# A change to a kernel

A Trainium2 kernel in raw Bass. Each change is traced through the code before it is run; then its result is given, and at the end why.

## The inputs

From the reference program:

~~~python
kernel_name = 'mk_adj_preln_d4_adj_r2_8f47ef'
~~~

The reference program's inputs, by name, type and shape:

~~~text
x: float32 [16, 512, 128]
adj: float32 [512, 512]
L0_gnn_W1: float32 [256, 128]
L0_gnn_b1: float32 [256]
L0_gnn_g1: float32 [256]
L0_gnn_be1: float32 [256]
L0_gnn_W2: float32 [128, 256]
L0_gnn_b2: float32 [128]
L0_gnn_g2: float32 [128]
L0_gnn_be2: float32 [128]
L1_gnn_Wg0: float32 [128, 128]
L1_gnn_bg0: float32 [128]
L1_gnn_Wg1: float32 [128, 128]
L1_gnn_bg1: float32 [128]
L1_gnn_Wih: float32 [4, 512, 128]
L1_gnn_Whh: float32 [4, 512, 128]
L1_gnn_bih: float32 [4, 512]
L1_gnn_bhh: float32 [4, 512]
L2_gnn_alpha_train: float32 [512]
L2_gnn_w: float32 [128, 128]
L2_gnn_d: float32 [128]
L2_gnn_fc_in_w: float32 [128, 128]
L2_gnn_fc_in_b: float32 [128]
L3_gnn_W1: float32 [128, 256]
L3_gnn_W2: float32 [256, 512]
L3_gnn_W3: float32 [512, 128]
~~~

## The kernel

This version passes the check below. Parts that the changes do not touch are left out, as marked.

~~~python
import numpy as np
STAGES = 9
def graph_stack_kernel(nc, d):
    import concourse.bass as bass
    from concourse import mybir
    from concourse.alu_op_type import AluOpType as ALU
    from contextlib import ExitStack, contextmanager
    from math import comb
    ACT = mybir.ActivationFunctionType
    AX = mybir.AxisListType
    f32, f32r = mybir.dt.float32, mybir.dt.float32r
    B, N, D = d["x"].shape
    P = 128
    NT = N // P
    C1 = d["L0_gnn_W1"].shape[0] // P
# ... lines 16 to 20 left out
    STEPS = 8
    DT = 1.0 / STEPS
    PAIRS = B // 2
    QUADS = B // 4
# ... lines 25 to 32 left out
    def as_f32(ap):
        return ap.bitcast(f32)
    def products(out, w, m, first, last):
        nc.tensor.matmul(out, w[0], m[0], start=first, stop=False)
        nc.tensor.matmul(out, w[0], m[1], start=False, stop=False)
        return nc.tensor.matmul(out, w[1], m[0], start=False, stop=last)
    with ExitStack() as top:
        def sb(ctx, name, shape, dt=f32):
            return ctx.enter_context(nc.sbuf_tensor(name, shape, dt))
# ... lines 42 to 45 left out
        def sem(ctx, name):
            in_stage.append(nc.alloc_semaphore(name=name, num=windows[0][len(in_stage)]))
            return in_stage[-1]
# ... lines 49 to 55 left out
        bank = [top.enter_context(nc.psum_tensor(f"bank{i}", [P, 512], f32)) for i in range(8)]
# ... lines 57 to 80 left out
        def wait_apart(eng, semaphore, value):
            eng.wait_ge(semaphore, value)
            for engine, passed in s_passed:
                if engine is eng:
                    eng.sem_inc(passed, 1)
# ... lines 86 to 108 left out
        def ln_rstd(dve, ln, q):
# ... lines 110 to 115 left out
            nc.vector.scalar_tensor_tensor(out=shift[:], in0=mv[:, :, :, 0], scalar=-1.0, in1=rstd[:],
                                           op0=ALU.mult, op1=ALU.mult).then_inc(ln.rstd_ready, 1)
# ... lines 118 to 125 left out
        def ln_split(eng, ln, s, q, used=None, used_at=None):
# ... lines 127 to 131 left out
            eng.tensor_tensor(HN[s][1][:], XN[s][:], as_f32(HN[s][0][:]), ALU.subtract).then_inc(ln.ready[s], 1)
# ... lines 133 to 136 left out
        def ln_first_stats(dve, ln):
            for s in range(2):
                dve.sem_inc(ln.ready[s], 1)
# ... lines 140 to 143 left out
        def ln_taken(eng, ln):
# ... lines 145 to 150 left out
            for semaphore, n in counts:
                eng.sem_inc(semaphore, n)
# ... lines 153 to 179 left out
        W2T = sb2(l0, "W2T", [P, C1, D])
        H1 = sb(l0, "H1", [P, C1, B, N])
# ... lines 182 to 190 left out
        with stage() as c:
# ... lines 192 to 218 left out
            s_hi = sem(c, "weight_hi_ready")
            s_lo = sem(c, "weight_lo_ready")
# ... lines 221 to 239 left out
            def _(sp):
                def load_x(q):
                    return sp.dma_start(X[:, 4 * q:4 * q + 4], d["x"][4 * q:4 * q + 4].rearrange("b (t p) f -> p b t f", p=P))
                sp.dma_start(A, d["adj"].rearrange("(t p) n -> p t n", p=P)).then_inc(s_A, 16)
                load_x(0).then_inc(s_x0, 16)
                srcs = {"bih": d["L1_gnn_bih"], "bhh": d["L1_gnn_bhh"]}
                for name in ("bih", "bhh"):
                    a, n = rows[name]
                    sp.dma_start(vrows[a:a + n, :], srcs[name].rearrange("l (g p) -> (l g) p", p=P)).then_inc(s_vec, 16)
                for name, key in (("b1", "L0_gnn_b1"), ("g1", "L0_gnn_g1"), ("be1", "L0_gnn_be1"), ("b2", "L0_gnn_b2"),
                                  ("g2", "L0_gnn_g2"), ("be2", "L0_gnn_be2"), ("bg1", "L1_gnn_bg1"),
                                  ("alpha", "L2_gnn_alpha_train"), ("d", "L2_gnn_d"), ("fcb", "L2_gnn_fc_in_b")):
                    a, n = rows[name]
                    sp.dma_start(vrows[a:a + n, :], d[key].rearrange("(r p) -> r p", p=P)).then_inc(s_vec, 16)
                sp.dma_start(wih, d["L1_gnn_Wih"].rearrange("l (g p) k -> p l g k", p=P)).then_inc(s_lw, 16)
                sp.dma_start(whh, d["L1_gnn_Whh"].rearrange("l (g p) k -> p l g k", p=P)).then_inc(s_lw, 16)
                for q in range(1, QUADS):
                    load_x(q).then_inc(s_x, 16)
                sp.dma_start(adj[:], d["adj"].rearrange("(t p) n -> p t n", p=P)).then_inc(s_x, 16)
                sp.dma_start(w_n[:], d["L2_gnn_w"]).then_inc(s_x, 16)
                sp.dma_start(fc_n[:], d["L2_gnn_fc_in_w"]).then_inc(s_x, 16)
            @block.scalar
            def _(act):
# ... lines 263 to 282 left out
                for j, (tiles, dst) in enumerate(w_jobs):
                    act.wait_ge(s_tr, j + 1)
                    nc.scalar.activation(dst[0], bank[4 + j % W_BANKS][:, 0:P * len(tiles)], ACT.Copy).then_inc(s_hi, 1)
            @block.gpsimd
            def _(pool):
                nc.gpsimd.memset(ident[:], 0.0).then_inc(s_const, 1)
                nc.gpsimd.memset(ones[:], 1.0).then_inc(s_const, 1)
                nc.gpsimd.memset(eps_col[:], EPS).then_inc(s_const, 1)
                pool.wait_ge(s_const, 3)
                nc.gpsimd.affine_select(out=ident[:], in_=ident[:], compare_op=ALU.not_equal, fill=1.0, base=0,
                                        pattern=[[-1, P]], channel_multiplier=1).then_inc(s_const, 1)
            @block.tensor
            def _(pe):
# ... lines 296 to 318 left out
                for j, (tiles, dst) in enumerate(w_jobs):
                    if j == 3:
                        pe.wait_ge(s_vecs, 1)
                    if j >= W_BANKS:
                        pe.wait_ge(s_lo, j - W_BANKS + 1)
# ... lines 324 to 327 left out
            def _(dve):
# ... lines 329 to 331 left out
                nc.vector.tensor_reduce(rowsum[:], A, AX.X, ALU.add).then_inc(s_sum, 1)
# ... lines 333 to 336 left out
                nc.vector.tensor_reduce(diag[:], diag_blocks[:], AX.X, ALU.add).then_inc(s_sum, 1)
                for u in range(NT):
                    dve.wait_ge(s_AThi, u + 1)
                    nc.vector.tensor_reduce(colsum[:, u:u + 1], bank[u][:], AX.X, ALU.add).then_inc(s_sum, 1)
                dve.wait_ge(s_sum, 3 + NT)
                nc.vector.scalar_tensor_tensor(out=deg[:], in0=rowsum[:], scalar=1.0, in1=colsum[:],
                                               op0=ALU.add, op1=ALU.add).then_inc(s_sum, 1)
                dve.wait_ge(s_sum, 4 + NT)
                nc.vector.tensor_tensor(deg[:], deg[:], diag[:], ALU.subtract).then_inc(s_deg, 1)
                for u in range(NT):
                    dve.wait_ge(s_AThi, u + 1)
                    nc.vector.tensor_tensor(AT[1][:, u], bank[u][:], as_f32(AT[0][:, u]), ALU.subtract).then_inc(s_ATlo, 1)
# ... lines 349 to 357 left out
                for t in range(NT):
                    nc.vector.tensor_scalar(A[:, t], A[:, t], dinv[:, t:t + 1], None, ALU.mult).then_inc(s_scaled, 1)
# ... lines 360 to 364 left out
                nc.vector.tensor_tensor(lstm_bias[:], vec[:, a:a + 4 * SKIPS], vec[:, b:b + 4 * SKIPS], ALU.add).then_inc(s_vecs, 1)
# ... lines 366 to 369 left out
                nc.vector.tensor_scalar(bias_g1[:], bank[5][:], col("bg1"), None, ALU.mult).then_inc(s_bc, 1)
# ... lines 371 to 377 left out
                for j, (tiles, dst) in enumerate(w_jobs):
                    dve.wait_ge(s_hi, j + 1)
                    nc.vector.tensor_tensor(dst[1], bank[4 + j % W_BANKS][:, 0:P * len(tiles)], as_f32(dst[0]),
                                            ALU.subtract).then_inc(s_lo, 1)
                ln_first_split(dve, ln)
                dve.wait_ge(s_x, 16 * (QUADS + 2))
        if STAGES >= 1:
            with stage() as c:
# ... lines 386 to 396 left out
                def _(pe):
                    def agg(q, s):
                        pe.wait_ge(ln.ready[s], q + 2)
                        aggregate(bank[s][:], HN[s], AhT).then_inc(s_agg, 1)
                    def pair(q, first, left):
                        for s in range(2):
                            b = 2 * q + s
                            pe.wait_ge(s_alo, b + 1)
                            for h in range(C1):
                                pe.wait_ge(s_h1, C1 * b + h + 1)
                                products(bank[2 + 2 * s + h][:], (W1T[0][:, h * P:(h + 1) * P], W1T[1][:, h * P:(h + 1) * P]),
                                         (AG[s][0][:], AG[s][1][:]), True, True).then_inc(s_w1, 1)
                            if left:
                                agg(q + 1, s)
                    agg(0, 0)
                    agg(0, 1)
                    all_pairs(pe, pair)
                @block.scalar
                def _(act):
# ... lines 416 to 418 left out
                    def h1(q, s):
                        b = 2 * q + s
                        for h in range(C1):
                            wait_apart(act, s_w1, C1 * b + h + 1)
                            out = H1[:, h, bass.ds(b, 1)].rearrange("p a n -> p (a n)")
# ... lines 424 to 437 left out
                    act.sem_inc(s_h1, FREE)
# ... lines 439 to 447 left out
                def _(pool):
                    ln_split_all(pool, ln, s_agg)
                @block.vector
                def _(dve):
                    def agg_lo(q, s):
                        dve.wait_ge(s_ahi, 2 * q + s + 1)
                        nc.vector.tensor_tensor(AG[s][1][:], bank[s][:], as_f32(AG[s][0][:]), ALU.subtract).then_inc(s_alo, 1)
                    def h1_stats(q, s):
                        b = 2 * q + s
                        for h in range(C1):
                            dve.wait_ge(s_h1, FREE + C1 * b + h + 1)
                            nc.vector.bn_stats(st1[:, h, bass.ds(b, 1)].rearrange("p a k -> p (a k)"),
                                               H1[:, h, bass.ds(b, 1)].rearrange("p a n -> p (a n)"))
# ... lines 461 to 471 left out
                    ln_taken(dve, ln)
                    ln_stats(dve, ln, 1)
                    ln_rstd(dve, ln, 1)
                    agg_lo(0, 0)
                    ln_stats(dve, ln, 2)
                    agg_lo(0, 1)
# ... lines 478 to 488 stand in the diff
                s_sc = sem(c, "bn1_scale_ready")
                s_y = sem(c, "bn1_applied")
                s_hi = sem(c, "bn1_hi_ready")
                s_lo = sem(c, "bn1_lo_ready")
                s_lo1 = sem(c, "bn1_lo_second_ready")
                s_w2 = sem(c, "w2_done")
                s_o = sem(c, "out2_ready")
                block = c.enter_context(nc.Block())
                @block.scalar
                def _(act):
# ... lines 499 to 525 stand in the diff
                        last = nc.vector.bn_aggr(bn[:, h], st1[:, h].rearrange("p b k -> p (b k)"))
                    last.then_inc(s_mv, 1)
                    dve.wait_ge(s_std, 1)
                    nc.vector.reciprocal(bn_rstd[:, 0:C1], bn_std[:, 0:C1]).then_inc(s_sc, 1)
                    dve.wait_ge(s_sc, 1)
                    g, be = rows["g1"][0], rows["be1"][0]
                    nc.vector.tensor_tensor(bn_scale[:, 0:C1], bn_rstd[:, 0:C1], vec[:, g:g + C1], ALU.mult).then_inc(s_sc, 1)
                    dve.wait_ge(s_sc, 2)
# ... lines 534 to 577 stand in the diff
                Y2 = [sb(c, f"Y2_{s}", [P, N]) for s in range(4)]
                s_mv = sem(c, "bn2_mv_ready")
                s_std = sem(c, "bn2_std_ready")
                s_sc = sem(c, "bn2_scale_ready")
                s_y = sem(c, "bn2_applied")
                s_t = sem(c, "bn2_transposed")
# ... lines 584 to 587 left out
                def _(act):
                    act.wait_ge(s_mv, 1)
                    nc.scalar.activation(bn_std[:, C1:C1 + 1], bn[:, C1, 1:2], ACT.Sqrt, bias=eps_col[:]).then_inc(s_std, 1)
                    act.wait_ge(s_sc, 4)
                    def normed(i):
                        for s in range(4):
                            b = 4 * i + s
                            wait_apart(act, s_t, b + 1)
                            nc.scalar.activation(Y2[s][:], H1[:, 0, bass.ds(b, 1)].rearrange("p a n -> p (a n)"), ACT.Identity,
                                                 bias=bn_shift[:, C1:C1 + 1], scale=bn_scale[:, C1:C1 + 1]).then_inc(s_y, 1)
                    with act.Fori(0, QUADS - 1) as i:
                        normed(i)
                    ln_std(act, ln, 0)
                    normed(QUADS - 1)
                    ln_apply(act, ln, 0, 0)
                    ln_apply(act, ln, 1, 0)
                @block.tensor
                def _(pe):
                    pe.sem_inc(s_t, 4)
                    with pe.Fori(0, QUADS) as i:
                        for s in range(4):
                            b = 4 * i + s
                            pe.wait_ge(s_y, b + 1)
                            pe.wait_ge(s_x, b + 1)
                            for t in range(NT):
                                last = nc.tensor.transpose(bank[s][:, t * P:(t + 1) * P], Y2[s][:, t * P:(t + 1) * P], ident[:])
                            last.then_inc(s_t, 1)
                @block.vector
                def _(dve):
                    dve.sem_inc(s_x, 4)
# ... lines 618 to 621 left out
                    nc.vector.tensor_tensor(bn_scale[:, C1:C1 + 1], bn_rstd[:, C1:C1 + 1], col("g2"), ALU.mult).then_inc(s_sc, 1)
                    dve.wait_ge(s_sc, 2)
                    nc.vector.tensor_tensor(bn_shift[:, C1:C1 + 1], bn[:, C1, 0:1], bn_scale[:, C1:C1 + 1], ALU.mult).then_inc(s_sc, 1)
                    dve.wait_ge(s_sc, 3)
                    nc.vector.tensor_tensor(bn_shift[:, C1:C1 + 1], col("be2"), bn_shift[:, C1:C1 + 1], ALU.subtract).then_inc(s_sc, 1)
                    def add(i):
                        for s in range(4):
                            b = 4 * i + s
                            dve.wait_ge(s_t, 4 + b + 1)
                            xb = X[:, bass.ds(b, 1)].rearrange("p a t f -> p (a t f)")
                            nc.vector.tensor_tensor(xb, bank[s][:], xb, ALU.add).then_inc(s_x, 1)
                    add(0)
                    dve.wait_ge(s_x, 4 + 2)
                    ln_first_stats(dve, ln)
                    add(1)
                    ln_rstd(dve, ln, 0)
                    with dve.Fori(0, QUADS - 2) as i:
                        add(i + 2)
                    ln_first_split(dve, ln)
        l0.close()
        if STAGES >= 2:
            H = sb2(l1, "H", [P, B, N])
            with stage() as c:
                AG = [sb2(c, f"AG1_{s}", [P, N]) for s in range(2)]
# ... lines 646 to 665 left out
                def _(pe):
# ... lines 667 to 678 left out
                    def wg1(q, s):
                        pe.wait_ge(s_a2lo, 2 * q + s + 1)
                        pe.wait_ge(s_t2, 2 * q + s + 1)
                        products(bank[6 + s][:], (Wg1[0][:], Wg1[1][:]), (AG2[s][0][:], AG2[s][1][:]), True, True).then_inc(s_g1, 1)
# ... lines 683 to 699 left out
                def _(act):
# ... lines 701 to 703 left out
                    def h1_hi(q, s):
                        act.wait_ge(s_t1, 2 * q + s + 1)
                        nc.scalar.activation(G1[s][0][:], T1[s][:], ACT.Relu).then_inc(s_h1hi, 1)
# ... lines 707 to 709 left out
                    def H_hi(q, s):
                        b = 2 * q + s
                        wait_apart(act, s_t2, 2 + b + 1)
                        nc.scalar.activation(H[0][:, bass.ds(b, 1)].rearrange("p a n -> p (a n)"), T2[s][:], ACT.Relu).then_inc(s_Hhi, 1)
# ... lines 714 to 743 left out
                def _(pool):
                    ln_split_all(pool, ln, s_a1)
                @block.vector
                def _(dve):
                    def agg1_lo(q, s):
                        dve.wait_ge(s_a1hi, 2 * q + s + 1)
                        nc.vector.tensor_tensor(AG[s][1][:], bank[s][:], as_f32(AG[s][0][:]), ALU.subtract).then_inc(s_a1lo, 1)
                    def t1(q, s):
                        dve.wait_ge(s_g0, 2 * q + s + 1)
                        nc.vector.tensor_tensor(T1[s][:].rearrange("p t f -> p (t f)"), bank[2 + s][:],
                                                bias_g0[:].rearrange("p t f -> p (t f)"), ALU.add).then_inc(s_t1, 1)
# ... lines 755 to 758 left out
                    def agg2_lo(q, s):
                        dve.wait_ge(s_a2hi, 2 * q + s + 1)
                        nc.vector.tensor_tensor(AG2[s][1][:], bank[4 + s][:], as_f32(AG2[s][0][:]), ALU.subtract).then_inc(s_a2lo, 1)
                    def t2(q, s):
                        dve.wait_ge(s_g1, 2 * q + s + 1)
                        nc.vector.tensor_tensor(T2[s][:], bank[6 + s][:], bias_g1[:], ALU.add).then_inc(s_t2, 1)
# ... lines 765 to 792 left out
                    dve.sem_inc(s_t2, 2)
# ... lines 794 to 842 left out
        if STAGES >= 3:
            with stage() as c:
# ... lines 845 to 884 left out
                def _(act):
# ... lines 886 to 901 left out
                    for s in range(2):
                        act.sem_inc(s_gate[s], 4)
# ... lines 904 to 906 left out
                def _(dve):
                    def new_cell(w, i, t, s):
                        done = 4 + w.gates(i, t)
                        c_, i_, f_, g_ = (v[:, 0:w.CC] for v in (cell[s], gate[s][I_], gate[s][F_], gate[s][G_]))
                        if t == 0:
                            dve.wait_ge(s_gate[s], done + 2)
                            nc.vector.tensor_tensor(c_, i_, g_, ALU.mult).then_inc(s_cell[s], 1)
                        else:
# ... lines 915 to 917 left out
                            nc.vector.tensor_tensor(inp[s][:, 0:w.CC], i_, g_, ALU.mult).then_inc(s_dve[s], 1)
                            dve.wait_ge(s_dve[s], w.sums0 + (w.p - 1) * i + t)
                            nc.vector.tensor_tensor(c_, c_, inp[s][:, 0:w.CC], ALU.add).then_inc(s_cell[s], 1)
                    def new_h(w, i, t, s):
                        dve.wait_ge(s_th[s], w.done(i, t) + 1)
                        nc.vector.tensor_tensor(hf[s][:, 0:w.CC], gate[s][O_][:, 0:w.CC], th[s][:, 0:w.CC], ALU.mult).then_inc(s_hf[s], 1)
                    def split_h(w, i, t, s):
                        hi, lo = (w.columns(H[part], i, t, s) if t == w.p - 1 else w.view(hs[s][part]) for part in range(2))
                        dve.wait_ge(s_hf[s], 2 * w.done(i, t) + 3)
                        nc.vector.tensor_copy(hi, w.view(hf[s])).then_inc(s_hf[s], 1)
                        dve.wait_ge(s_hf[s], 2 * w.done(i, t) + 4)
                        nc.vector.tensor_tensor(lo, w.view(hf[s]), as_f32(hi), ALU.subtract).then_inc(s_h[s], 1)
                    def turn(w, i):
                        for n, (t, s) in enumerate(w.steps):
                            step_before = prior(w, i, n)
                            place = 1 if w.p == 1 else 0 if t == 0 and s == 0 else 2
# ... lines 934 to 943 left out
                    for s in range(2):
                        dve.sem_inc(s_h[s], 1)
                        dve.sem_inc(s_hf[s], 2)
# ... lines 947 to 949 left out
        if STAGES >= 2:
            with stage() as c:
                SLOTS = 8
                BY_VECTOR = (0, 2, 5)
                Y = [sb(c, f"Yl1_{s}", [P, N]) for s in range(SLOTS)]
# ... lines 955 to 958 left out
                def join(eng, g, s):
                    b = SLOTS * g + s
                    eng.wait_ge(s_t, b + 1)
                    eng.tensor_tensor(Y[s][:], as_f32(H[0][:, bass.ds(b, 1)]).rearrange("p a n -> p (a n)"),
                                      as_f32(H[1][:, bass.ds(b, 1)]).rearrange("p a n -> p (a n)"), ALU.add).then_inc(s_y[s], 1)
                @block.gpsimd
                def _(pool):
                    with pool.Fori(0, B // SLOTS) as g:
                        for s in range(SLOTS):
                            if s not in BY_VECTOR:
                                join(nc.gpsimd, g, s)
                @block.tensor
                def _(pe):
                    pe.sem_inc(s_t, SLOTS)
                    with pe.Fori(0, B // SLOTS) as g:
                        for s in range(SLOTS):
                            b = SLOTS * g + s
                            pe.wait_ge(s_y[s], g + 1)
                            pe.wait_ge(s_x, b + 1)
                            for t in range(NT):
                                last = nc.tensor.transpose(bank[s][:, t * P:(t + 1) * P], Y[s][:, t * P:(t + 1) * P], ident[:])
                            last.then_inc(s_t, 1)
                @block.vector
                def _(dve):
                    def add(g, s):
                        b = SLOTS * g + s
                        dve.wait_ge(s_t, SLOTS + b + 1)
                        xb = X[:, bass.ds(b, 1)].rearrange("p a t f -> p (a t f)")
                        nc.vector.tensor_tensor(xb, bank[s][:], xb, ALU.add).then_inc(s_x, 1)
                    def batches(g, more):
                        for s in range(SLOTS):
                            add(g, s)
                            if s == 1:
                                join(nc.vector, g, 5)
                            if s == 3 and more:
                                join(nc.vector, g + 1, 0)
                            if s == 5 and more:
                                join(nc.vector, g + 1, 2)
                    dve.sem_inc(s_x, SLOTS)
                    join(nc.vector, 0, 0)
                    join(nc.vector, 0, 2)
                    with dve.Fori(0, B // SLOTS - 1) as g:
                        batches(g, True)
                    batches(B // SLOTS - 1, False)
        l1.close()
        KB = 3
        KI = (STEPS + KB) // KB
        assert KB * KI == STEPS + 1
        if STAGES >= 4:
            l2 = top.enter_context(ExitStack())
            PT = sb2(l2, "PT", [P, NT, N])
            P2T = sb2(l2, "P2T", [P, NT, N])
            P3T = sb2(l2, "P3T", [P, NT, N])
            Ms = sb2(l2, "Ms", [P, KB, KI, D])
            bias_w = sb(l2, "bias_w", [P, NT, KI, D])
            with stage() as c:
                Pn = sb(c, "Pn", [P, NT, N])
                Pns = sb2(c, "Pns", [P, NT, N])
                alpha_half = sb(c, "alpha_half", [P, NT])
                diag_col = sb(c, "diag_col", [P, NT])
                d_col = sb(c, "d_col", [P, 1])
                wT = sb(c, "wT", [P, D])
                wTd = sb(c, "wTd", [P, D])
                fcb_all = sb(c, "fcb_all", [P, P])
# ... lines 1023 to 1028 stand in the diff
                p2pair = sb(c, "p2pair", [P, NT, 2])
                s_sig = sem(c, "l2_alpha_ready")
                s_v = sem(c, "l2_columns_ready")
                s_Pn = sem(c, "P_rows_ready")
                s_wt = sem(c, "l2_w_transposed")
                s_wts = sem(c, "l2_w_columns_ready")
# ... lines 1035 to 1040 stand in the diff
                s_PTlo = sem(c, "PT_lo_ready")
                s_Pnhi = sem(c, "Pn_hi_ready")
                s_Pnlo = sem(c, "Pn_lo_ready")
                s_pow = sem(c, "P_power_tile_done")
                s_powhi = sem(c, "P_power_hi_ready")
                s_powlo = sem(c, "P_power_lo_ready")
                s_p1 = sem(c, "p1_ready")
                s_p2 = sem(c, "p2_done")
                s_mhi = sem(c, "M_hi_ready")
                s_b = sem(c, "bias_parts_ready")
                ln = LN(c, "first_l2")
                block = c.enter_context(nc.Block())
                def place(j):
# ... lines 1054 to 1059 stand in the diff
                    nc.scalar.activation(alpha_half[:], vec[:, a:a + NT], ACT.Sigmoid).then_inc(s_sig, 1)
                    act.wait_ge(s_Pn, NT + 1)
                    for t in range(NT):
                        nc.scalar.activation(Pns[0][:, t], Pn[:, t], ACT.Copy).then_inc(s_Pnhi, 1)
                    for u in range(NT):
                        act.wait_ge(s_PT, u + 1)
                        nc.scalar.activation(PT[0][:, u], bank[u][:], ACT.Copy).then_inc(s_PThi, 1)
                    ln_std(act, ln, 0)
                    for n in range(2 * NT):
                        act.wait_ge(s_pow, n + 1)
                        m, u = power(n)
                        nc.scalar.activation(m[0][:, u], bank[u][:], ACT.Copy).then_inc(s_powhi, 1)
                        if 1 <= n <= 2:
                            ln_apply(act, ln, n - 1, 0)
                    act.wait_ge(s_m, STEPS + 1)
                    nc.scalar.activation(Ms[0][:], M[:], ACT.Copy).then_inc(s_mhi, 1)
                @block.tensor
                def _(pe):
# ... lines 1078 to 1085 left out
                    for i in range(STEPS + 1):
                        pe.wait_ge(s_q, i + 1)
# ... lines 1088 to 1090 left out
                        nc.tensor.matmul(fr[:, 0:D], fc_n[:], Q[:, i], start=True, stop=True)
                        nc.tensor.matmul(fr[:, D:2 * D], fcb_all[:], Q[:, i], start=True, stop=True).then_inc(s_F, 1)
                        if 1 <= i < STEPS:
                            nc.tensor.matmul(bank[4][:, 0:D], Q[:, i], Q[:, 1], start=True, stop=True).then_inc(s_weff, 1)
                        if i >= 1:
# ... lines 1096 to 1110 left out
                            for k in range(NT):
                                last = products(bank[u][:], (Pns[0][:, k, u * P:(u + 1) * P], Pns[1][:, k, u * P:(u + 1) * P]),
# ... lines 1113 to 1115 left out
                def _(dve):
                    nc.vector.tensor_scalar(fcb_all[:], ones[:], col("fcb"), None, ALU.mult)
                    nc.vector.tensor_copy(Q[:, 0], ident[:]).then_inc(s_q, 1)
                    nc.vector.tensor_scalar(d_col[:], col("d"), 0.0, 1.0, ALU.max, ALU.min).then_inc(s_v, 1)
                    dve.wait_ge(s_sig, 1)
                    nc.vector.tensor_scalar(alpha_half[:], alpha_half[:], 0.5 * DT, None, ALU.mult).then_inc(s_v, 1)
                    dve.wait_ge(s_v, 2)
                    nc.vector.tensor_scalar(diag_col[:], alpha_half[:], -1.0, 1.0 - DT, ALU.mult, ALU.add).then_inc(s_v, 1)
                    dve.wait_ge(s_wt, 1)
                    nc.vector.tensor_copy(wT[:], bank[4][:, 0:D]).then_inc(s_wts, 1)
                    nc.vector.tensor_scalar(wTd[:], bank[4][:, 0:D], d_col[:], None, ALU.mult).then_inc(s_wts, 1)
                    for t in range(NT):
                        nc.vector.tensor_scalar(Pn[:, t], adj[:, t], alpha_half[:, t:t + 1], None, ALU.mult).then_inc(s_Pn, 1)
                    dve.wait_ge(s_Pn, NT)
                    dve.wait_ge(s_v, 3)
                    for t in range(NT):
                        blk = Pn[:, t, t * P:(t + 1) * P]
                        last = nc.vector.scalar_tensor_tensor(out=blk, in0=ident[:], scalar=diag_col[:, t:t + 1], in1=blk,
                                                              op0=ALU.mult, op1=ALU.add)
                    last.then_inc(s_Pn, 1)
                    dve.wait_ge(s_weff, 1)
                    nc.vector.tensor_scalar(Q[:, 1], bank[4][:, 0:D], DT, None, ALU.mult).then_inc(s_q, 1)
                    for t in range(NT):
                        dve.wait_ge(s_Pnhi, t + 1)
                        nc.vector.tensor_tensor(Pns[1][:, t], Pn[:, t], as_f32(Pns[0][:, t]), ALU.subtract).then_inc(s_Pnlo, 1)
                    for u in range(NT):
                        dve.wait_ge(s_PThi, u + 1)
                        nc.vector.tensor_tensor(PT[1][:, u], bank[u][:], as_f32(PT[0][:, u]), ALU.subtract).then_inc(s_PTlo, 1)
                    for i in range(STEPS + 1):
                        if 1 <= i < STEPS:
                            dve.wait_ge(s_weff, i + 1)
                            nc.vector.tensor_copy(Q[:, i + 1], bank[4][:, 0:D]).then_inc(s_q, 1)
                        dve.wait_ge(s_q, i + 1)
# ... lines 1149 to 1161 stand in the diff
                        if i == 0:
                            nc.vector.tensor_copy(M[:, k, o], fr[:, 0:D])
                        else:
                            nc.vector.scalar_tensor_tensor(out=M[:, k, o], in0=fr[:, 0:D], scalar=float(comb(STEPS, j)), in1=M[:, k, o],
                                                           op0=ALU.mult, op1=ALU.add)
                        nc.vector.tensor_scalar(R[:, k, o], fr[:, D:2 * D], float(comb(STEPS, j)), None, ALU.mult).then_inc(s_m, 1)
                        if i >= 1:
# ... lines 1169 to 1171 left out
                            nc.vector.tensor_tensor(m[1][:, u], bank[u][:], as_f32(m[0][:, u]), ALU.subtract).then_inc(s_powlo, 1)
# ... lines 1173 to 1178 left out
                        if i == STEPS - 2:
# ... lines 1180 to 1182 left out
                            nc.vector.tensor_tensor(p2[:], p2pair[:, :, 0], p2pair[:, :, 1], ALU.add).then_inc(s_b, 1)
                            dve.wait_ge(s_m, i + 1)
                            dve.wait_ge(s_b, 2)
                            for t in range(NT):
                                last = nc.vector.tensor_scalar(bias_w[:, t], R[:, 2], p2[:, t:t + 1], None, ALU.mult)
                            last.then_inc(s_b, 1)
                        if i == STEPS - 1:
                            dve.wait_ge(s_m, i + 1)
                            dve.wait_ge(s_b, 3)
                            for t in range(NT):
                                last = nc.vector.scalar_tensor_tensor(out=bias_w[:, t], in0=R[:, 1], scalar=p1[:, t:t + 1], in1=bias_w[:, t],
                                                                      op0=ALU.mult, op1=ALU.add)
                            last.then_inc(s_b, 1)
                        if i == 2:
                            dve.wait_ge(s_Pn, NT + 1)
                            nc.vector.tensor_reduce(p1[:], Pn[:], AX.X, ALU.add).then_inc(s_p1, 1)
# ... lines 1199 to 1201 left out
                            nc.vector.tensor_tensor(p1s[:, :, 1], p1[:], as_f32(p1s[:, :, 0]), ALU.subtract).then_inc(s_p1, 1)
                    dve.wait_ge(s_m, STEPS + 1)
                    dve.wait_ge(s_b, 4)
                    for t in range(NT):
                        nc.vector.tensor_tensor(bias_w[:, t], bias_w[:, t], R[:, 0], ALU.add)
                    dve.wait_ge(s_mhi, 1)
                    nc.vector.tensor_tensor(Ms[1][:], M[:], as_f32(Ms[0][:]), ALU.subtract)
            with stage() as c:
                Y = [[sb2(c, f"Y{k}_{s}", [P, N]) for k in range(KB)] for s in range(2)]
                WF = sb(c, "WF", [P, KI, 4, NT, D])
# ... lines 1212 to 1230 left out
                def _(pe):
# ... lines 1232 to 1238 left out
                    def w(q, s, begins=None):
                        b = 2 * q + s
                        pe.wait_ge(s_ylo, KB * b + KB)
# ... lines 1242 to 1284 left out
                def _(act):
                    def y_hi(q, s):
                        for k in range(KB):
                            act.wait_ge(s_y, KB * (2 * q + s) + k + 1)
# ... lines 1289 to 1291 left out
                    def z_hi(q, s, h):
                        act.wait_ge(s_we, 2 + NT * (2 * q + s) + NT)
                        nc.scalar.activation(Z[0][:, 2 * h + s], WF[:, KI - 1, 2 * h + s], ACT.Copy).then_inc(s_zhi, 1)
# ... lines 1295 to 1326 left out
                def _(pool):
                    def residual(g, j):
                        pool.wait_ge(s_we, 2 + NT * (4 * g + j) + NT)
                        nc.gpsimd.tensor_tensor(WF[:, 0, j].rearrange("p t f -> p (t f)"), WF[:, 0, j].rearrange("p t f -> p (t f)"),
                                                X[:, bass.ds(4 * g + j, 1)].rearrange("p a t f -> p (a t f)"), ALU.add).then_inc(s_wx, 1)
                    def quad(g, more):
                        for h in range(2):
                            q = 2 * g + h
                            ln_split(pool, ln, 1, q + 1, s_y, KB * (2 * q + 2))
                            if h == 0 or more:
                                ln_split(pool, ln, 0, q + 2, s_y, KB * (2 * q + 3))
                            residual(g, 2 * h)
                            residual(g, 2 * h + 1)
                    ln_taken(pool, ln)
                    ln_split(pool, ln, 0, 1, s_y, KB)
                    with pool.Fori(0, QUADS - 1) as g:
                        quad(g, True)
                    quad(QUADS - 1, False)
                @block.vector
                def _(dve):
                    def y_lo(q, s):
                        for k in range(KB):
                            dve.wait_ge(s_yhi, KB * (2 * q + s) + k + 1)
                            nc.vector.tensor_tensor(Y[s][k][1][:], bank[3 * s + k][:], as_f32(Y[s][k][0][:]), ALU.subtract).then_inc(s_ylo, 1)
                    def w_out(q, s, h):
                        j = 2 * h + s
                        for t in range(NT):
                            dve.wait_ge(s_w, NT * (2 * q + s) + t + 1)
                            nc.vector.tensor_tensor(WF[:, :, j, t], bank[6 + t % 2][:, 0:KI * D].rearrange("p (i f) -> p i f", i=KI),
                                                    bias_w[:, t], ALU.add).then_inc(s_we, 1)
                    def z_lo(g, j):
                        dve.wait_ge(s_zhi, 4 * g + j + 1)
                        nc.vector.tensor_tensor(Z[1][:, j], WF[:, KI - 1, j], as_f32(Z[0][:, j]), ALU.subtract).then_inc(s_z, 1)
                    def quad(g, more):
# ... lines 1361 to 1377 left out
                        for t in range(NT):
                            dve.wait_ge(s_r1, NT * g + t + 1)
                            nc.vector.tensor_tensor(WF[:, 1, :, t], bank[6 + t % 2][:].rearrange("p (b f) -> p b f", b=4), WF[:, 1, :, t],
                                                    ALU.add).then_inc(s_t1, 1)
                            dve.wait_ge(s_z1hi, NT * g + t + 1)
                            nc.vector.tensor_tensor(Z1[1][:, :, t], WF[:, 1, :, t], as_f32(Z1[0][:, :, t]), ALU.subtract).then_inc(s_z1, 1)
# ... lines 1384 to 1386 left out
                        for t in range(NT):
                            dve.wait_ge(s_r2, NT * g + t + 1)
                            nc.vector.tensor_tensor(X[:, bass.ds(4 * g, 4), t], bank[6 + t % 2][:].rearrange("p (b f) -> p b f", b=4),
                                                    WF[:, 0, :, t], ALU.add).then_inc(s_xo, 1)
                    dve.sem_inc(s_we, 2)
                    dve.sem_inc(s_xo, 2)
# ... lines 1393 to 1401 left out
        if STAGES >= 5:
# ... lines 1403 to 1406 left out
            with stage() as c:
# ... lines 1408 to 1415 left out
                s_hi = sem(c, "l3_matrix_hi_ready")
                block = c.enter_context(nc.Block())
                @block.sync
                def _(sp):
                    sp.dma_start(w1f[:], d["L3_gnn_W1"]).then_inc(s_w, 16)
                    sp.dma_start(w2f[:], d["L3_gnn_W2"].rearrange("(t p) n -> p t n", p=P)).then_inc(s_w, 16)
                    sp.dma_start(w3f[:], d["L3_gnn_W3"].rearrange("(t p) n -> p t n", p=P)).then_inc(s_w, 16)
                @block.tensor
                def _(pe):
                    pe.wait_ge(s_sq, NT)
                    for u in range(NT):
                        for t in range(NT):
                            last = nc.tensor.transpose(bank[u][:, t * P:(t + 1) * P], A3[:, t, u * P:(u + 1) * P], ident[:])
                        last.then_inc(s_T, 1)
                @block.gpsimd
                def _(pool):
                    for t in range(NT - 1, NT):
                        nc.gpsimd.tensor_tensor(A3[:, t], adj[:, t], adj[:, t], ALU.mult).then_inc(s_sq, 1)
                @block.scalar
                def _(act):
                    for u in range(NT):
                        act.wait_ge(s_T, u + 1)
                        nc.scalar.activation(WqT[0][:, u], bank[u][:], ACT.Copy).then_inc(s_hi, 1)
                    act.wait_ge(s_w, 48)
                    nc.scalar.activation(W1s[0][:], w1f[:], ACT.Copy).then_inc(s_whi, 1)
                    nc.scalar.activation(W2s[0][:], w2f[:], ACT.Copy).then_inc(s_whi, 1)
                    nc.scalar.activation(W3s[0][:], w3f[:], ACT.Copy).then_inc(s_whi, 1)
                @block.vector
                def _(dve):
                    for t in range(NT - 1):
                        nc.vector.tensor_tensor(A3[:, t], adj[:, t], adj[:, t], ALU.mult).then_inc(s_sq, 1)
                    for u in range(NT):
                        dve.wait_ge(s_hi, u + 1)
                        nc.vector.tensor_tensor(WqT[1][:, u], bank[u][:], as_f32(WqT[0][:, u]), ALU.subtract)
                    dve.wait_ge(s_whi, 3)
                    nc.vector.tensor_tensor(W1s[1][:], w1f[:], as_f32(W1s[0][:]), ALU.subtract)
                    nc.vector.tensor_tensor(W2s[1][:], w2f[:], as_f32(W2s[0][:]), ALU.subtract)
                    nc.vector.tensor_tensor(W3s[1][:], w3f[:], as_f32(W3s[0][:]), ALU.subtract)
            with stage() as c:
# ... lines 1455 to 1569 left out
                def _(act):
# ... lines 1571 to 1575 left out
                    def h1_hi(q, s):
                        for n in range(HB):
                            act.wait_ge(s_h1, HB * (2 * q + s) + n + 1)
                            nc.scalar.activation(GH[s][0][:, 2 * n:2 * n + 2], bank[4 * s + 1 + n][:].rearrange("p (t f) -> p t f", t=2),
                                                 ACT.Relu).then_inc(s_h1hi, 1)
# ... lines 1581 to 1584 left out
                    def h2_hi(q, s):
                        for o in range(H3B):
                            act.wait_ge(s_h2, H3B * (2 * q + s) + o + 1)
                            nc.scalar.activation(H2[s][0][:, o], bank[4 * s + H2BANK[o]][:], ACT.Relu).then_inc(s_h2hi, 1)
# ... lines 1589 to 1633 left out
                def _(pool):
                    ln_split_all(pool, ln, s_u1)
                @block.vector
                def _(dve):
                    def u1_lo(q, s):
                        dve.wait_ge(s_u1hi, 2 * q + s + 1)
                        nc.vector.tensor_tensor(U1[s][1][:], bank[4 * s][:], as_f32(U1[s][0][:]), ALU.subtract).then_inc(s_u1lo, 1)
                    def h1_lo(q, s):
                        for n in range(HB):
                            dve.wait_ge(s_h1hi, HB * (2 * q + s) + n + 1)
                            nc.vector.scalar_tensor_tensor(out=GH[s][1][:, 2 * n:2 * n + 2], in0=bank[4 * s + 1 + n][:].rearrange("p (t f) -> p t f", t=2),
                                                           scalar=0.0, in1=as_f32(GH[s][0][:, 2 * n:2 * n + 2]), op0=ALU.max, op1=ALU.subtract).then_inc(s_h1lo, 1)
                    def u2_lo(q, s):
                        for f in range(H3A):
                            dve.wait_ge(s_u2hi, H3A * (2 * q + s) + f + 1)
                            nc.vector.tensor_tensor(U2[s][1][:, f], bank[4 * s + U2BANK[f]][:], as_f32(U2[s][0][:, f]), ALU.subtract).then_inc(s_u2lo, 1)
                    def h2_lo(q, s):
                        for o in range(H3B):
                            dve.wait_ge(s_h2hi, H3B * (2 * q + s) + o + 1)
                            nc.vector.scalar_tensor_tensor(out=H2[s][1][:, o], in0=bank[4 * s + H2BANK[o]][:], scalar=0.0,
                                                           in1=as_f32(H2[s][0][:, o]), op0=ALU.max, op1=ALU.subtract).then_inc(s_h2lo, 1)
# ... lines 1655 to 1700 left out
                def _(sp):
                    with sp.Fori(0, QUADS) as g:
                        for t in range(NT):
                            sp.wait_ge(s_fo, 1 + NT * g + t + 1)
                            sp.dma_start(d["out"][bass.ds(4 * g, 4), t * P:(t + 1) * P, :].rearrange("b p f -> p b f"),
                                         X[:, bass.ds(4 * g, 4), t]).then_inc(s_out, 16)
                    sp.wait_ge(s_out, 16 * NT * QUADS)
# ... lines 1708 to 1712 left out
                def _(sp):
                    for q in range(4):
                        sp.dma_start(d["out"][4 * q:4 * q + 4].rearrange("b (t p) f -> p b t f", p=P), X[:, 4 * q:4 * q + 4]).then_inc(s_out, 16)
                    sp.wait_ge(s_out, 64)
# ... lines 1717 to 1730 left out
~~~

## The check

Each version is built for the chip and then run in the instruction-level simulator with its race detector on. The run must end, and the outputs must be finite and agree with the reference within bounds. A version can fail by a data race, a semaphore race, a deadlock, NaN or inf, wrong values, a read of memory that it has not written, or a refusal by the build. The simulator fills memory that was never written with NaN and refuses most reads of bytes that still belong to an earlier tile.

## Change 1, to the kernel above

~~~diff
--- before.py
+++ after.py
@@ -478,11 +478,11 @@
                     all_pairs(dve, pair)
             l0a.close()
             with stage() as c:
-                Y1 = [sb(c, f"Y1_{s}", [P, C1, N]) for s in range(2)]
+                Y1 = [sb(c, f"Y1_{s}", [P, C1, N]) for s in range(4)]
                 Y1s = [sb2(c, f"Y1s_{s}", [P, C1, N]) for s in range(2)]
                 DVE_COLS = C1 * N // 2
                 def low_part(eng, s, cols):
-                    y, hi, lo = (v.rearrange("p c n -> p (c n)") for v in (Y1[s][:], as_f32(Y1s[s][0][:]), Y1s[s][1][:]))
+                    y, hi, lo = (v.rearrange("p c n -> p (c n)") for v in (Y1[s][:], as_f32(Y1s[s % 2][0][:]), Y1s[s % 2][1][:]))
                     return eng.tensor_tensor(lo[:, cols], y[:, cols], hi[:, cols], ALU.subtract)
                 s_mv = sem(c, "bn1_mv_ready")
                 s_std = sem(c, "bn1_std_ready")
@@ -499,27 +499,32 @@
                     act.wait_ge(s_mv, 1)
                     nc.scalar.activation(bn_std[:, 0:C1], bn[:, 0:C1, 1], ACT.Sqrt, bias=eps_col[:]).then_inc(s_std, 1)
                     act.wait_ge(s_sc, 4)
-                    def bn1(q, s, ahead=True):
+                    def bn1(g, s, ahead=True):
+                        b = 4 * g + s
                         if ahead:
-                            act.wait_ge(s_lo, 2 * (q - 1) + s + 1)
-                            wait_apart(act, s_lo1, 2 * (q - 1) + s + 1)
+                            act.wait_ge(s_lo, b - 3)
+                            wait_apart(act, s_lo1, b - 3)
                         for h in range(C1):
-                            nc.scalar.activation(Y1[s][:, h], H1[:, h, bass.ds(2 * q + s, 1)].rearrange("p a n -> p (a n)"), ACT.Relu,
+                            nc.scalar.activation(Y1[s][:, h], H1[:, h, bass.ds(b, 1)].rearrange("p a n -> p (a n)"), ACT.Relu,
                                                  bias=bn_shift[:, h:h + 1], scale=bn_scale[:, h:h + 1]).then_inc(s_y, 1)
-                    def out2(q, s):
-                        b = 2 * q + s
+                    def out2(g, s):
+                        b = 4 * g + s
                         wait_apart(act, s_w2, b + 1)
                         nc.scalar.activation(H1[:, 0, bass.ds(b, 1)].rearrange("p a n -> p (a n)"), bank[s][:], ACT.Identity,
                                              bias=col("b2")).then_inc(s_o, 1)
-                    act.sem_inc(s_o, 2)
+                    act.sem_inc(s_o, 4)
                     bn1(0, 0, ahead=False)
                     bn1(0, 1, ahead=False)
-                    with act.Fori(0, PAIRS - 1) as q:
-                        for s in range(2):
-                            bn1(q + 1, s)
-                            out2(q, s)
-                    out2(PAIRS - 1, 0)
-                    out2(PAIRS - 1, 1)
+                    bn1(0, 2, ahead=False)
+                    out2(0, 0)
+                    bn1(0, 3, ahead=False)
+                    out2(0, 1)
+                    with act.Fori(0, QUADS - 1) as g:
+                        for s in range(4):
+                            bn1(g + 1, s)
+                            out2(g + s // 2, (s + 2) % 4)
+                    out2(QUADS - 1, 2)
+                    out2(QUADS - 1, 3)
                 @block.vector
                 def _(dve):
                     for h in range(C1):
@@ -534,44 +539,47 @@
                     nc.vector.tensor_tensor(bn_shift[:, 0:C1], bn[:, 0:C1, 0], bn_scale[:, 0:C1], ALU.mult).then_inc(s_sc, 1)
                     dve.wait_ge(s_sc, 3)
                     nc.vector.tensor_tensor(bn_shift[:, 0:C1], vec[:, be:be + C1], bn_shift[:, 0:C1], ALU.subtract).then_inc(s_sc, 1)
-                    def split(q, s, ahead=True):
-                        b = 2 * q + s
+                    def split(g, s, ahead=True):
+                        b = 4 * g + s
                         dve.wait_ge(s_y, C1 * b + C1)
                         if ahead:
                             dve.wait_ge(s_w2, b - 1)
-                        nc.vector.tensor_copy(Y1s[s][0][:], Y1[s][:]).then_inc(s_hi, 1)
+                        nc.vector.tensor_copy(Y1s[s % 2][0][:], Y1[s][:]).then_inc(s_hi, 1)
                         dve.wait_ge(s_hi, b + 1)
                         low_part(nc.vector, s, slice(0, DVE_COLS)).then_inc(s_lo, 1)
-                    def out2_stats(q, s):
-                        b = 2 * q + s
-                        dve.wait_ge(s_o, 2 + b + 1)
+                    def out2_stats(g, s):
+                        b = 4 * g + s
+                        dve.wait_ge(s_o, 4 + b + 1)
                         nc.vector.bn_stats(st2[:, bass.ds(b, 1)].rearrange("p a k -> p (a k)"),
                                            H1[:, 0, bass.ds(b, 1)].rearrange("p a n -> p (a n)"))
                     split(0, 0, ahead=False)
                     split(0, 1, ahead=False)
-                    with dve.Fori(0, PAIRS - 1) as q:
-                        for s in range(2):
-                            split(q + 1, s)
-                            out2_stats(q, s)
-                    out2_stats(PAIRS - 1, 0)
-                    out2_stats(PAIRS - 1, 1)
+                    split(0, 2)
+                    out2_stats(0, 0)
+                    split(0, 3)
+                    out2_stats(0, 1)
+                    with dve.Fori(0, QUADS - 1) as g:
+                        for s in range(4):
+                            split(g + 1, s)
+                            out2_stats(g + s // 2, (s + 2) % 4)
+                    out2_stats(QUADS - 1, 2)
+                    out2_stats(QUADS - 1, 3)
                 @block.gpsimd
                 def _(pool):
-                    with pool.Fori(0, PAIRS) as i:
-                        for s in range(2):
-                            b = 2 * i + s
-                            pool.wait_ge(s_hi, b + 1)
+                    with pool.Fori(0, QUADS) as g:
+                        for s in range(4):
+                            pool.wait_ge(s_hi, 4 * g + s + 1)
                             low_part(nc.gpsimd, s, slice(DVE_COLS, C1 * N)).then_inc(s_lo1, 1)
                 @block.tensor
                 def _(pe):
-                    with pe.Fori(0, PAIRS) as i:
-                        for s in range(2):
-                            b = 2 * i + s
+                    with pe.Fori(0, QUADS) as g:
+                        for s in range(4):
+                            b = 4 * g + s
                             pe.wait_ge(s_lo, b + 1)
                             pe.wait_ge(s_lo1, b + 1)
                             pe.wait_ge(s_o, b + 1)
                             for h in range(C1):
-                                last = products(bank[s][:], (W2T[0][:, h], W2T[1][:, h]), (Y1s[s][0][:, h], Y1s[s][1][:, h]),
+                                last = products(bank[s][:], (W2T[0][:, h], W2T[1][:, h]), (Y1s[s % 2][0][:, h], Y1s[s % 2][1][:, h]),
                                                 h == 0, h == C1 - 1)
                             last.then_inc(s_w2, 1)
             with stage() as c:
@@ -1023,6 +1031,7 @@
                 Q = sb(c, "Q", [P, STEPS + 1, D])
                 M = sb(c, "M", [P, KB, KI, D])
                 R = sb(c, "R", [P, KB, KI, D])
+                Qt = sb(c, "Qt", [P, STEPS, D])
                 p1 = sb(c, "p1", [P, NT])
                 p1s = sb(c, "p1s", [P, NT, 2], f32r)
                 p2 = sb(c, "p2", [P, NT])
@@ -1035,6 +1044,7 @@
                 s_weff = sem(c, "Q_product_done")
                 s_q = sem(c, "Q_power_ready")
                 s_F = sem(c, "F_and_r_done")
+                s_mp = sem(c, "M_sums_ready")
                 s_m = sem(c, "M_terms_added")
                 s_PT = sem(c, "P_transposed")
                 s_PThi = sem(c, "PT_hi_ready")
@@ -1054,6 +1064,20 @@
                     return j % KB, j // KB
                 def power(n):
                     return (P2T, n) if n < NT else (P3T, n - NT)
+                @block.gpsimd
+                def _(pool):
+                    for i in range(STEPS):
+                        pool.wait_ge(s_q, i + 1)
+                        if i >= 1:
+                            pool.wait_ge(s_mp, i)
+                        for j in range(STEPS - i):
+                            k, o = place(j)
+                            if i == 0:
+                                last = nc.gpsimd.tensor_scalar(M[:, k, o], Q[:, 0], DT, None, ALU.mult)
+                            else:
+                                nc.gpsimd.tensor_scalar(Qt[:, j], Q[:, i], DT * comb(i + j, j), None, ALU.mult)
+                                last = nc.gpsimd.tensor_tensor(M[:, k, o], M[:, k, o], Qt[:, j], ALU.add)
+                        last.then_inc(s_mp, 1)
                 @block.scalar
                 def _(act):
                     a = rows["alpha"][0]
@@ -1149,13 +1173,8 @@
                         if i >= 1:
                             dve.wait_ge(s_m, i)
                         dve.wait_ge(s_F, i + 1)
-                        for j in range(STEPS - i):
-                            k, o = place(j)
-                            if i == 0:
-                                nc.vector.tensor_scalar(M[:, k, o], Q[:, 0], DT, None, ALU.mult)
-                            else:
-                                nc.vector.scalar_tensor_tensor(out=M[:, k, o], in0=Q[:, i], scalar=DT * comb(i + j, j), in1=M[:, k, o],
-                                                               op0=ALU.mult, op1=ALU.add)
+                        if i >= 1:
+                            dve.wait_ge(s_mp, i)
                         j = STEPS - i
                         k, o = place(j)
                         fr = bank[5 + i % 2]
~~~

### Trace

1. The diff, hunk by hunk.
 - BN1 stage buffers: `Y1` goes from 2 to 4; `Y1s` stays at 2 and is indexed `s % 2`.
 - BN1 scalar: groups of four batches; waits on `s_lo`, `s_lo1`, `s_w2`; seeds `s_o` by 4; banks 0..3.
 - BN1 vector, gpsimd, tensor: the same regrouping; touches `s_hi`, `s_lo`, `s_lo1`, `s_w2`, `s_o`.
 - L2 stage: new SBUF buffer `Qt` `[P, STEPS, D]` and new semaphore `s_mp`.
 - L2 gpsimd: a new block that forms the sums in `M`, from `Q`, through `Qt`.
 - L2 vector: the `M` sum loop goes; `dve.wait_ge(s_mp, i)` comes in for i >= 1.

2. BN1, reuse of `Y1`. Does `bn1` overwrite a slot that is still being read? For b = 4 (g = 1, s = 0), ACT waits `s_lo >= 1` and `s_lo1 >= 1`, which are the low parts of batch 0, the previous user of `Y1[0]`. The DVE copy from `Y1[0]` precedes its low part through `dve.wait_ge(s_hi, b + 1)`. For b = 7 the waits are 4 and 4, so batch 3. For the last batch, B-1, they are B-4. Batches 0..3 take fresh slots without waits. Each reuse is covered.

3. BN1, reuse of `Y1s[s % 2]`. `split` for b = 2 waits `s_w2 >= 1`, so the PE has finished batch 0. For b = 5 it waits 4, so batches 0..3 are done, batch 3 being the former user of slot 1. Pool's read and write for batch 0 precede that product, because PE waits `s_lo1 >= b + 1`. `split(0, 2)` and `split(0, 3)` use `ahead=True`, giving 1 and 2. Closed by `dve.wait_ge(s_w2, b - 1)`.

4. BN1, banks and `s_o`. PE for batch b writes `bank[s]` after `s_o >= b + 1`. With a seed of 4, b = 0..3 need at most 4 and pass at once; b = 4 needs 5, meaning `out2` of batch 0 has emptied bank 0. DVE stats wait `4 + b + 1`, matching the seed. `out2(b)` waits `s_w2 >= b + 1` before reading the bank. Batch b and batch b-4 share a bank, and nothing else in the printed stage uses banks 0..3.

5. BN1, indices and liveness. In the loop, `out2(g + s // 2, (s + 2) % 4)` gives 4g+2, 4g+3, 4g+4, 4g+5 for s = 0..3. Batches 0 and 1 come before the loop; the last trip, g = QUADS-2, ends at 4*QUADS-3; the tail does 4*QUADS-2 and 4*QUADS-1. Each batch occurs once, and the stats use the same indices.
 Could the order stall? ACT issues bn1 of 0, 1, 2, then `out2` of 0. That needs split 0, low part 0 and PE 0, none of which needs a later ACT item. DVE then does split 2 (`s_y` from bn1 2, `s_w2 >= 1`), then stats 0 (`out2` of 0). In the loop, bn1(b) needs low parts of b-4, then `out2(b-2)` needs split(b-2), already free to run. No cycle forms.
 `out2(b)` overwrites `H1[:, 0, b]` only after `s_w2 >= b + 1`, which follows the split of b and so the `bn1` read. The contents of `s_passed` are in left-out lines.

6. L2, `M` between Pool and DVE. Pool at step i writes j = 0..7-i; DVE at step i writes j = 8-i. The last Pool step touching j = 8-i is i-1. DVE waits `s_mp >= i`, which is Pool steps 0..i-1. At i = 1 (j = 7): only Pool step 0 touched it, wait 1. At i = 4 (j = 4): Pool steps 0..3, wait 4. At i = 8 (j = 0): wait 8, and Pool makes exactly 8 increments. At i = 0 DVE writes j = 8, never touched by Pool. ACT reads all of `M` after `s_m >= STEPS + 1`, behind all of these. Ordered.

7. L2, `Q`. Pool reads `Q[:, i]` after `s_q >= i + 1`; DVE increments `s_q` once per power in order, and no printed line rewrites a power. The waits on `s_q` by Pool add no new increments, so no cycle arises: DVE step i waits for Pool steps up to i-1, which need only `Q` up to i-1.

8. L2, legality. `tensor_scalar` with an immediate and `tensor_tensor` on f32 SBUF operands are elementwise work; neither `M`, `Q` nor `Qt` is in PSUM, which the Trainium skill bars to GpSimd. `Qt` adds STEPS*D*4 = 4 KiB per partition if D is 128; the total cannot be formed from the printed lines.

9. L2, Pool against itself on `M`. At i = 1, `tensor_tensor` reads and rewrites `M[:, k, o]`, written by Pool at i = 0. `pool.wait_ge(s_mp, i)` demands 1, given by the last instruction of step 0. Pool therefore waits on its own semaphore for this dependency, and that same wait covers reuse of `Qt[:, j]` between steps i and i+1.

10. L2, Pool against itself on `Qt` within a step. At i = 1, j = 0:
 `nc.gpsimd.tensor_scalar(Qt[:, j], Q[:, i], ...)` writes 512 bytes per partition of `Qt[:, 0]`.
 `last = nc.gpsimd.tensor_tensor(M[:, k, o], M[:, k, o], Qt[:, j], ALU.add)` is the very next instruction and reads those bytes.
 Does anything order them? The `tensor_scalar` carries no `then_inc`, and no `wait_ge` stands between; the only increment, `last.then_inc(s_mp, 1)`, comes after the whole j loop. The pair recurs for j = 0..6 at i = 1, j = 0..3 at i = 4, and j = 0 at i = 7: 28 unordered pairs.
 The removed `scalar_tensor_tensor` did multiply and add in one instruction, so no such intermediate existed.

11. Can issue order on Pool close that? The Trainium skill's GPSIMD page says that completion gates only what waits on the instruction's semaphore and does not hold back the next Pool instruction. Its measured stale read concerns partitions of a different core, whereas here each core reads its own partitions. So silicon might give right values. The detector judges ordering of such a pair by semaphores or a drain, however, and inside a block the printed code places a wait at the comparable same-engine reads after writes: `pool.wait_ge(s_const, 3)` before `affine_select`, `dve.wait_ge(s_hi, b + 1)` before `low_part`, and `s_mp` in step 9. The `Qt` pair has none, and remains open.

12. Weighing. BN1 closes at every slot, bank and count; `M` and `Q` are ordered across engines. The one open access is Pool's read of `Qt[:, j]` right after its own write, with no wait, on every schedule from i = 1. The doubt left is whether the detector counts Pool's per-core order as ordering. The likeliest result is a data race reported on `Qt`.

Verdict before the run: it fails with a data race (chance of passing: 24 in 100).

### Result

The version failed with a data race.

~~~text
RaceCondition: Single-core race (core 0)
READ(Qt) without proper synchronization with prior op WRITE(Qt) which is Pool instruction #101, but this READ is only synchronized with Pool instructions through #100.
Prior Instruction I-5563 :  PL TensorScalarPtr wait:S[M_sums_ready]>=1 out=[dt.float32@Qt_set:[[1024, 128], [1, 128]]] in=[dt.float32@Q_set+128:[[1152, 128], [1, 128]], 0.125] op0=AluOpType.mult reverse0=False op1=AluOpType.bypass reverse1=False apply_transpose=False is_tensor_scalar_addr=False is_scalar_tensor_tensor=False is_tensor_tensor_scan=False negate_second_output=False 
Current Instruction I-5564 :  PL TensorTensor out=[dt.float32@M_set:[[1152, 128], [1, 128]]] in=[dt.float32@M_set:[[1152, 128], [1, 128]], dt.float32@Qt_set:[[1024, 128], [1, 128]]] op=AluOpType.add 
~~~

## Trying a fix

Step 10 found this fault. The message's WRITE(Qt), Pool instruction #101 (I-5563), is its `tensor_scalar`; the READ (I-5564) is its `tensor_tensor`, synchronized only through #100. The scalar 0.125 is DT * comb(i + j, j) with j = 0, and `Q_set+128` is `Q[:, 1]`, so i = 1, j = 0.

~~~diff
--- before.py
+++ after.py
@@ -1070,5 +1070,9 @@
                         pool.wait_ge(s_q, i + 1)
                         if i >= 1:
-                            pool.wait_ge(s_mp, i)
+                            pool.wait_ge(s_mp, 2 * i - 1)
+                            for j in range(STEPS - i):
+                                last = nc.gpsimd.tensor_scalar(Qt[:, j], Q[:, i], DT * comb(i + j, j), None, ALU.mult)
+                            last.then_inc(s_mp, 1)
+                            pool.wait_ge(s_mp, 2 * i)
                         for j in range(STEPS - i):
                             k, o = place(j)
@@ -1076,5 +1080,4 @@
                                 last = nc.gpsimd.tensor_scalar(M[:, k, o], Q[:, 0], DT, None, ALU.mult)
                             else:
-                                nc.gpsimd.tensor_scalar(Qt[:, j], Q[:, i], DT * comb(i + j, j), None, ALU.mult)
                                 last = nc.gpsimd.tensor_tensor(M[:, k, o], M[:, k, o], Qt[:, j], ALU.add)
                         last.then_inc(s_mp, 1)
@@ -1175,5 +1178,5 @@
                         dve.wait_ge(s_F, i + 1)
                         if i >= 1:
-                            dve.wait_ge(s_mp, i)
+                            dve.wait_ge(s_mp, 2 * i - 1)
                         j = STEPS - i
                         k, o = place(j)
~~~

All products of a step now precede a wait for `s_mp` at 2 * i, and the sums follow it. Step 0 ends at 1 and step i at 2 * i + 1, so both waits for the previous step need 2 * i - 1; the last is 15, exactly what Pool reaches. No buffer or semaphore is added. The main risk is a second fault hidden behind the first, perhaps in BN1 where `s_passed` rests on left-out lines. Chance of passing: 86 in 100.

The patched version passed the check.

The run confirms that the `Qt` fault is cured and that nothing hidden behind it fails the check; the patched version was not run on a chip. `pool.wait_ge(s_mp, 2 * i)` adds a real wait before the adds. The vector engine's `2 * i - 1` still names the end of Pool's step i-1. Given up is the alternation of multiply and add: the first add of a step now waits for all its products.

## Why change 1 failed

The deciding rule comes from the message: Pool program order does not count as synchronization for a Pool read after a Pool write. Before the change there was no such pair on `Qt`, since one vector instruction multiplied and added without a scratch buffer.

Harm on a chip is unclear. Both operands start at partition 0, so each core reads its own partitions, while the stale read that the Trainium skill reports as measured concerns a different core.

The trace in hindsight. The forecast of a data race on `Qt` was right, and step 10 decided it; its count of 28 pairs recounts as 7+6+5+4+3+2+1. Step 11 took the detector to go by semaphores and step 12 kept a doubt about it; the message settles that for this pair. Step 5 left `s_passed` to left-out lines, and step 8 could not total the space. The patched version keeps the BN1 regrouping and Pool's sums in `M`, with `s_mp` now counting twice in each step from i = 1, and the check accepted both in the simulator.

To carry over. When one fused multiply-add is split into two Pool instructions through a scratch buffer, check that the write into the scratch is covered by an increment that Pool waits on before the read, or that an explicit drain on Pool stands between them. This checker does not accept Pool program order for that pair.
